# A change to a kernel

A Trainium2 kernel in raw Bass. Each change is traced through the code before it is run; then its result is given, and at the end why.

## The inputs

From the reference program:

~~~python
kernel_name = 'mk_prb_d4_jaxref_r4_7b2543'
~~~

The reference program's inputs, by name, type and shape:

~~~text
L0_attn_x: float32 [1, 2048, 512]
L0_attn_Wq: float32 [512, 512]
L0_attn_bq: float32 [512]
L0_attn_Wk: float32 [512, 512]
L0_attn_bk: float32 [512]
L0_attn_Wv: float32 [512, 512]
L0_attn_bv: float32 [512]
L0_attn_Wg: float32 [512, 512]
L0_attn_bg: float32 [512]
L0_ffn_lut: float32 [16]
L0_ffn_gate_idx: int32 [1376, 512]
L0_ffn_up_idx: int32 [1376, 512]
L0_ffn_down_idx: int32 [512, 1376]
L1_attn_CQ_w: float32 [128, 512]
L1_attn_CQ_b: float32 [128]
L1_attn_CQC_w: float32 [0, 128]
L1_attn_CQC_b: float32 [0]
L1_attn_CQR_w: float32 [128, 512]
L1_attn_CQR_b: float32 [128]
L1_attn_CKV_w: float32 [128, 512]
L1_attn_CKV_b: float32 [128]
L1_attn_CKR_w: float32 [128, 512]
L1_attn_CKR_b: float32 [128]
L1_attn_CKC_w: float32 [0, 128]
L1_attn_CKC_b: float32 [0]
L1_attn_CV_w: float32 [128, 128]
L1_attn_CV_b: float32 [128]
L1_attn_OUT_w: float32 [512, 128]
L1_attn_OUT_b: float32 [512]
L1_ffn_wq_gate: int32 [1408, 512]
L1_ffn_s_gate: float32 [1408]
L1_ffn_wq_up: int32 [1408, 512]
L1_ffn_s_up: float32 [1408]
L1_ffn_wq_down: int32 [512, 1408]
L1_ffn_s_down: float32 [512]
L2_attn_weight_qkv: float32 [1536, 512]
L2_attn_weight_out: float32 [512, 512]
L2_ffn_Wr: float32 [512, 64]
L2_ffn_router_bias: float32 [64]
L2_ffn_Wg: float32 [64, 512, 128]
L2_ffn_Wu: float32 [64, 512, 128]
L2_ffn_Wd: float32 [64, 128, 512]
L2_ffn_Sg: float32 [2, 512, 512]
L2_ffn_Su: float32 [2, 512, 512]
L2_ffn_Sd: float32 [2, 512, 512]
L3_attn_Wq: float32 [512, 512]
L3_attn_bq: float32 [512]
L3_attn_Wk: float32 [512, 512]
L3_attn_bk: float32 [512]
L3_attn_Wv: float32 [512, 512]
L3_attn_bv: float32 [512]
L3_attn_Wo: float32 [512, 512]
L3_attn_bo: float32 [512]
L3_ffn_W_gate: float32 [16, 512]
L3_ffn_W_qkv: float32 [1536, 512]
~~~

## The kernel

This version passes the check below. Parts that the changes do not touch are left out, as marked.

~~~python
import numpy as np
import concourse.bass as bass
from concourse import mybir
from contextlib import ExitStack
F32, BF16, I32, U32 = mybir.dt.float32, mybir.dt.bfloat16, mybir.dt.int32, mybir.dt.uint32
ALU = mybir.AluOpType
ACT = mybir.ActivationFunctionType
X_AXIS = mybir.AxisListType.X
P = 128
T = 2048
D = 512
C = D // P
TB = 512
NB = T // TB
TT = T // P
TPB = TB // P
# ... lines 17 to 27 left out
NEG = -3.0e38
BANKS = 8
class Tally:
    def __init__(self, nc, ctx, name, base=0):
        self.sem = ctx.enter_context(nc.semaphore(name))
        self.base = base
class Chain:
    def __init__(self, tally):
        self.tally, self.engine, self.n = tally, None, 0
    def start(self, engine, passed=0):
        self.engine, self.at, self.n = engine, self.tally.base + passed, 0
    def link(self, ins):
        ins.then_inc(self.tally.sem, 1)
        self.n += 1
        self.engine.wait_ge(self.tally.sem, self.at + self.n)
    def mark(self, ins):
        ins.then_inc(self.tally.sem, 1)
        self.n += 1
class Groups:
    def __init__(self, core, kinds, blocks=NB):
        self.kinds, self.core, self.blocks = kinds, core, blocks
        self.total = {e: kinds.count(e) for e in "av"}
        self.filled0 = core.filled.base
        self.base = {"a": core.emptied_a.base, "v": core.emptied_v.base}
# ... lines 52 to 56 left out
    def wait_emptied(self, eng, b, g):
        e = self.kinds[g]
        tally = self.core.emptied_a if e == "a" else self.core.emptied_v
        eng.wait_ge(tally.sem, self.base[e] + b * self.total[e] + self.kinds[:g + 1].count(e))
    def wait_filled(self, eng, b, g):
        eng.wait_ge(self.core.filled.sem, self.filled0 + b * len(self.kinds) + g + 1)
    def wait_block(self, eng, b):
        eng.wait_ge(self.core.emptied_v.sem, self.base["v"] + b * self.total["v"])
    def close(self):
        self.core.filled.base += self.blocks * len(self.kinds)
        self.core.emptied_a.base += self.blocks * self.total["a"]
        self.core.emptied_v.base += self.blocks * self.total["v"]
class Core:
    def __init__(self, nc, ctx, io):
        self.nc, self.io = nc, io
        def sb(name, shape, dt=F32):
            return ctx.enter_context(nc.sbuf_tensor(name, shape, dt))
# ... lines 74 to 80 stand in the diff
        self.ps = ctx.enter_context(nc.psum_tensor("ps", [P, BANKS, 512], F32))
        def tally(name, base=0):
            return Tally(nc, ctx, name, base)
        self.loaded = tally("loaded")
        self.stored = tally("stored", 1)
        self.const = tally("const")
        self.filled = tally("filled")
        self.emptied_a = tally("emptied_a", 1)
        self.emptied_v = tally("emptied_v", 1)
        self.v_chain, self.a_chain = tally("v_chain"), tally("a_chain")
        self.ln_mean, self.ln_centred, self.ln_squared = tally("ln_mean"), tally("ln_centred"), tally("ln_squared")
        self.ln_var, self.ln_std, self.ln_rstd, self.xn_ready = (
            tally("ln_var"), tally("ln_std"), tally("ln_rstd"), tally("xn_ready"))
        self.split_a, self.split_v = tally("split_a"), tally("split_v")
class Norm:
    def __init__(self, core, ctx, layer):
        self.core, self.layer = core, layer
        nc = core.nc
        def sb(name, shape):
            return ctx.enter_context(nc.sbuf_tensor(f"{name}{layer}", shape, F32))
# ... lines 101 to 105 left out
    def count(self, b):
        return NB * (self.layer - self.core.start) + b + 1
# ... lines 108 to 118 left out
    def scalar(self, act, b):
# ... lines 120 to 123 left out
        act.activation(self.std[:, :], k.ps[:, 1, :], ACT.Sqrt, bias=k.eps[:, 0:1]).then_inc(k.ln_std.sem, 1)
    def vector(self, dve, b):
        k = self.core
        dve.wait_ge(k.ln_mean.sem, self.count(b))
        dve.tensor_tensor(self.xc[:, :, :], k.x[:, :, bass.ds(b * TB, TB)],
                          k.ps[:, 0, :].unsqueeze(1).to_broadcast([P, C, TB]), ALU.subtract)\
           .then_inc(k.ln_centred.sem, 1)
        dve.wait_ge(k.ln_std.sem, self.count(b))
        dve.reciprocal(self.rstd[:, :], self.std[:, :]).then_inc(k.ln_rstd.sem, 1)
        dve.wait_ge(k.ln_rstd.sem, self.count(b))
        dve.wait_ge(k.ln_centred.sem, self.count(b))
        dve.tensor_tensor(self.xn[:, :, :], self.xc[:, :, :],
                          self.rstd[:, :].unsqueeze(1).to_broadcast([P, C, TB]), ALU.mult)\
           .then_inc(k.xn_ready.sem, 1)
def project(pe, out, weights, moving, chunks=C):
    for c in range(chunks):
        m = pe.matmul(out, weights(c), moving(c), start=c == 0, stop=c == chunks - 1)
    return m
def setup(core):
    nc, k = core.nc, core
    with nc.Block() as block:
        @block.sync
        def _(sp):
            for b in range(NB):
                sp.dma_start(k.x[:, :, b * TB:(b + 1) * TB],
                             k.io["xT"].rearrange("(c p) t -> p c t", p=P)[:, :, b * TB:(b + 1) * TB])\
                  .then_inc(k.loaded.sem, 16)
            sp.wait_ge(k.loaded.sem, 16 * NB)
        @block.vector
        def _(dve):
# ... lines 154 to 170 stand in the diff
        eng.dma_start(dst, src).then_inc(core.loaded.sem, 16)
    core.loaded.base += 16 * len(pairs)
def layer0(core):
    nc, k, io = core.nc, core, core.io
    with ExitStack() as ctx:
        def sb(name, shape, dt=F32):
            return ctx.enter_context(nc.sbuf_tensor(name, shape, dt))
        wa = sb("wa", [P, 4, C, D])
        ba = sb("ba", [P, 4, C])
        wf = sb("wf", [P, 24 * PIECE])
        w_gate = wf[:, 0:C * H1].rearrange("p (c n) -> p c n", c=C)
        w_up = wf[:, C * H1:2 * C * H1].rearrange("p (c n) -> p c n", c=C)
        w_down = wf[:, 2 * C * H1:2 * C * H1 + J0 * D].rearrange("p (j n) -> p j n", j=J0)
        loads = [(wa[:, :, :, :], io["L0_w"]), (ba[:, :, :], io["L0_b"])]
# ... lines 185 to 195 left out
        with nc.Block() as block:
            @block.tensor
            def _(pe):
                with pe.Fori(0, NB) as b:
                    grp.wait_block(pe, b)
                    norm.tensor(pe, b)
                    for g in range(4 * C):
                        grp.wait_free(pe, b, g)
                        oc, which = g // 4, g % 4
                        project(pe, k.ps[:, grp.bank(g), :], lambda c: wa[:, which, c, oc * P:(oc + 1) * P],
                                lambda c: norm.xn[:, c, :]).then_inc(k.filled.sem, 1)
                    for j in range(J0):
                        rows = min(P, H0 - j * P)
# ... lines 209 to 214 left out
                    for oc in range(C):
                        grp.wait_free(pe, b, down + oc)
                        for j in range(J0):
                            rows = min(P, H0 - j * P)
# ... lines 219 to 222 left out
            def _(act):
                with act.Fori(0, NB) as b:
                    norm.scalar(act, b)
                    for oc in range(C):
# ... lines 227 to 231 left out
                        act.activation(v_sb[:, oc % 2, :], k.ps[:, grp.bank(4 * oc), :], ACT.Identity,
                                       bias=ba[:, 0, oc:oc + 1]).then_inc(k.emptied_a.sem, 1)
                        grp.wait_filled(act, b, 4 * oc + 2)
                        act.activation(g_sb[:, oc % 2, :], k.ps[:, grp.bank(4 * oc + 2), :], ACT.Sigmoid,
                                       bias=ba[:, 2, oc:oc + 1]).then_inc(k.emptied_a.sem, 1)
                    for j in range(J0):
                        rows = min(P, H0 - j * P)
# ... lines 239 to 245 left out
            def _(dve):
                chain.start(dve)
                chain.link(dve.memset(carry[:, :], 0.0))
                with dve.Fori(0, NB) as b:
                    norm.vector(dve, b)
                    chain.start(dve, 1 + b * per_block)
                    for oc in range(C):
                        grp.wait_filled(dve, b, 4 * oc + 1)
                        grp.wait_emptied(dve, b, 4 * oc)
                        dve.scalar_tensor_tensor(kv[:, :], k.ps[:, grp.bank(4 * oc + 1), :], ba[:, 1, oc:oc + 1],
                                                 v_sb[:, oc % 2, :], ALU.add, ALU.mult).then_inc(k.emptied_v.sem, 1)
# ... lines 257 to 262 left out
                        dve.scalar_tensor_tensor(qg[:, :], k.ps[:, grp.bank(4 * oc + 3), :], ba[:, 3, oc:oc + 1],
                                                 g_sb[:, oc % 2, :], ALU.add, ALU.mult).then_inc(k.emptied_v.sem, 1)
# ... lines 265 to 268 left out
                    for j in range(J0):
                        rows = min(P, H0 - j * P)
# ... lines 271 to 273 left out
                        dve.tensor_tensor(h[0:rows, j, :], k.ps[0:rows, grp.bank(g + 1), :], sg[0:rows, j % 2, :],
                                          ALU.mult).then_inc(k.emptied_v.sem, 1)
# ... lines 276 to 283 left out
def look_up(core, wf, loads):
    nc, k, io = core.nc, core, core.io
    pieces = 24
    with ExitStack() as ctx:
        def sb(name, shape, dt=F32):
            return ctx.enter_context(nc.sbuf_tensor(name, shape, dt))
        table, step = sb("table", [P, LUT]), sb("step", [P, LUT // 2])
# ... lines 291 to 298 left out
        with nc.Block() as block:
            @block.sync
            def _(sp):
# ... lines 302 to 309 left out
                for dst, src in loads:
                    sp.dma_start(dst, src).then_inc(k.loaded.sem, 16)
                sp.wait_ge(k.loaded.sem, k.loaded.base + 16 + 16 * len(loads))
            @block.vector
            def _(dve):
                dve.wait_ge(k.loaded.sem, k.loaded.base + 16)
                pairs = table[:, :].rearrange("p (n two) -> p n two", two=2)
                dve.tensor_tensor(step[:, :], pairs[:, :, 1], pairs[:, :, 0], ALU.subtract).then_inc(k.v_chain.sem, 1)
# ... lines 318 to 337 left out
            def _(act):
                act.wait_ge(k.v_chain.sem, k.v_chain.base + 1)
                with act.Fori(0, pieces // 2) as i:
                    for p in range(2):
                        n = 2 * i + p
                        act.wait_ge(bit0_ready.sem, n + 1)
                        for q in range(8):
                            m = act.activation(cand[:, q, :], bit0[:, p, :], ACT.Identity,
                                               bias=table[:, 2 * q:2 * q + 1], scale=step[:, q:q + 1])
# ... lines 347 to 353 left out
class Split:
    def __init__(self, core, ctx, name, items):
        self.core, self.items = core, items
        nc = core.nc
        self.parts = ctx.enter_context(nc.sbuf_tensor("parts" + name, [P, 2, 3, TB], BF16))
# ... lines 359 to 369 left out
    def scalar_1(self, act, b, i, src, scale, rows=P):
        self.wait_free(act, b, i)
        act.activation(self.parts[0:rows, i % 2, 0, :], src, ACT.Copy, scale=scale)\
           .then_inc(self.core.split_a.sem, 1)
    def vector_1(self, dve, b, i, src, scale, rows=P):
        dve.wait_ge(self.core.split_a.sem, self.a0 + self.step(b, i) + 1)
        dve.scalar_tensor_tensor(self.rest[0:rows, i % 2, :], src, scale, self.parts[0:rows, i % 2, 0, :],
                                 ALU.mult, ALU.subtract).then_inc(self.core.split_v.sem, 1)
    def scalar_2(self, act, b, i, rows=P):
        act.wait_ge(self.core.split_v.sem, self.v0 + self.step(b, i) + 1)
        act.activation(self.parts[0:rows, i % 2, 1, :], self.rest[0:rows, i % 2, :], ACT.Copy)\
           .then_inc(self.core.split_a.sem, 1)
    def vector_2(self, dve, b, i, rows=P):
        dve.wait_ge(self.core.split_a.sem, self.a0 + self.step(b, i) + 2)
        dve.tensor_tensor(self.parts[0:rows, i % 2, 2, :], self.rest[0:rows, i % 2, :],
                          self.parts[0:rows, i % 2, 1, :], ALU.subtract).then_inc(self.core.split_v.sem, 1)
    def store(self, sp, b, i, dst, rows=P, after=0):
        if after is not None:
            sp.wait_ge(self.core.split_v.sem, self.v0 + self.step(b, i + after) + 2)
        sp.dma_start(dst[:, :, bass.ds(b * TB, TB)].rearrange("a r t -> r a t"),
                     self.parts[0:rows, i % 2, :, :]).then_inc(self.stored[i % 2].sem, 16)
    def wait_done(self, act, b, i):
        act.wait_ge(self.core.split_v.sem, self.v0 + self.step(b, i) + 1)
    def wait_stores(self, sp):
        for n in range(2):
            sp.wait_ge(self.stored[n].sem, 16 * NB * self.per_buffer[n] + 1)
# ... lines 396 to 583 stand in the diff
        def sb(name, shape, dt=F32):
            return ctx.enter_context(nc.sbuf_tensor(name, shape, dt))
        v_all = sb("v1_all", [P, TT, P])
        with ExitStack() as inner:
            layer1_blocks(core, inner, v_all)
        attention(core, "1", 8, 16, io["q1_parts"], io["k1_parts"], v_all, io["o1"])
        w_out, b_out = sb("w_out1", [P, 1, D]), sb("b_out1", [P, C])
        project_out(core, ctx, "1", io["o1"], None, w_out, b_out,
                    [(w_out[:, 0, :], io["L1_out_w"]), (b_out[:, :], io["L1_out_b"])])
def project_out(core, ctx, name, heads_out, added, weights, bias, loads, result=None):
    nc, k = core.nc, core
    chunks = weights.shape[1]
    o_in = ctx.enter_context(nc.sbuf_tensor("o_in" + name, [P, 2, chunks, TB], F32))
    a_in = ctx.enter_context(nc.sbuf_tensor("a_in" + name, [P, 2, C, TB], F32)) if added is not None else None
    arrived = [Tally(nc, ctx, f"o_arrived{name}{n}") for n in range(2)]
    per = 2 if added is not None else 1
# ... lines 600 to 602 left out
    with nc.Block() as block:
        @block.sync
        def _(sp):
            load(sp, core, loads)
            def fetch(b, p):
                sp.dma_start(o_in[:, p, :, :], heads_out.rearrange("(c p) t -> p c t", p=P)
                             [:, :, bass.ds(b * TB, TB)]).then_inc(arrived[p].sem, 16)
                if added is not None:
                    sp.dma_start(a_in[:, p, :, :], added.rearrange("(c p) t -> p c t", p=P)
                                 [:, :, bass.ds(b * TB, TB)]).then_inc(arrived[p].sem, 16)
# ... lines 613 to 616 left out
            if result is not None:
# ... lines 618 to 621 left out
                sp.wait_ge(k.stored.sem, k.stored.base + 16 * NB)
        @block.tensor
        def _(pe):
            pe.wait_ge(k.loaded.sem, k.loaded.base)
            for b in range(NB):
                grp.wait_block(pe, b)
                pe.wait_ge(arrived[b % 2].sem, 16 * per * (b // 2 + 1))
                for oc in range(C):
                    project(pe, k.ps[:, grp.bank(oc), :], lambda c: weights[:, c, oc * P:(oc + 1) * P],
                            lambda c: o_in[:, b % 2, c, :], chunks).then_inc(k.filled.sem, 1)
        @block.vector
        def _(dve):
            dve.wait_ge(k.loaded.sem, k.loaded.base)
            for b in range(NB):
                chain.start(dve, b * per_chain)
                for oc in range(C):
                    xs = k.x[:, oc, b * TB:(b + 1) * TB]
                    if added is not None:
                        dve.wait_ge(arrived[b % 2].sem, 16 * per * (b // 2 + 1))
# ... lines 641 to 677 left out
def layer1_blocks(core, ctx, v_all):
    nc, k, io = core.nc, core, core.io
    def sb(name, shape, dt=F32):
        return ctx.enter_context(nc.sbuf_tensor(name, shape, dt))
# ... lines 682 to 709 left out
    with nc.Block() as block:
# ... lines 711 to 745 left out
        def _(act):
            with act.Fori(0, NB) as b:
                grp.wait_block(act, b)
                act.dma_start(wave[:, :, :], io["L1_wave"][:, :, bass.ds(b * TB, TB)]).then_inc(wave_in.sem, 16)
                norm.scalar(act, b)
                for n, g in enumerate((Q, K_)):
                    grp.wait_filled(act, b, g)
                    act.activation(plain[:, n, :], k.ps[:, grp.bank(g), :], ACT.Identity,
                                   bias=bp[:, 2 * n:2 * n + 1]).then_inc(k.emptied_a.sem, 1)
# ... lines 755 to 757 left out
                for n in range(2):
                    act.wait_ge(k.v_chain.sem, chain.tally.base + b * per_block + 2 * n + 2)
# ... lines 760 to 771 left out
        def _(dve):
            split.prime(dve)
            with dve.Fori(0, NB) as b:
# ... lines 775 to 777 left out
                for n, (g, r) in enumerate(((Q, RQ), (K_, RK))):
# ... lines 779 to 784 left out
                    dve.wait_ge(k.v_chain.sem, chain.at + chain.n)
# ... lines 786 to 796 left out
                for j in range(J1):
# ... lines 798 to 800 left out
                    dve.scalar_tensor_tensor(h[:, j, :], k.ps[:, grp.bank(g + 1), :], s_hid[:, 1, j:j + 1],
                                             sg[:, j % 2, :], ALU.mult, ALU.mult).then_inc(k.emptied_v.sem, 1)
                for oc in range(C):
                    grp.wait_filled(dve, b, DOWN + oc)
                    xs = k.x[:, oc, bass.ds(b * TB, TB)]
                    dve.scalar_tensor_tensor(xs, k.ps[:, grp.bank(DOWN + oc), :], s_down[:, oc:oc + 1], xs,
                                             ALU.mult, ALU.add).then_inc(k.emptied_v.sem, 1)
# ... lines 808 to 810 left out
def layer2(core):
    nc, k, io = core.nc, core, core.io
    with ExitStack() as ctx:
        def sb(name, shape, dt=F32):
            return ctx.enter_context(nc.sbuf_tensor(name, shape, dt))
        rows = sb("rows", [P, TT, D])
# ... lines 817 to 825 left out
def layer2_blocks(core, ctx, rows, logits):
    nc, k, io = core.nc, core, core.io
    def sb(name, shape, dt=F32):
        return ctx.enter_context(nc.sbuf_tensor(name, shape, dt))
# ... lines 830 to 919 left out
def route(core, ctx, logits, slot_in, slot_out, share):
    nc, k, io = core.nc, core, core.io
    def sb(name, shape, dt=F32):
        return ctx.enter_context(nc.sbuf_tensor(name, shape, dt))
    E, PAD = EXPERTS, 8
    TAKEN, NONE = -7.0, -5.0
    row = sb("row", [P, 4, TT])
    expd = sb("expd", [P, TT, E])
    score = sb("score", [P, TT, E + PAD])
# ... lines 929 to 931 left out
    before = sb("before", [P, TT, E])
    place = sb("place", [P, TT, E])
    which, one, got = sb("which", [P, 1, E]), sb("one", [P, TT, E]), sb("got", [P, 4, TT])
# ... lines 935 to 1020 left out
def experts(core, ctx, rows, slot_in, slot_out, share):
    nc, k, io = core.nc, core, core.io
    def sb(name, shape, dt=F32):
        return ctx.enter_context(nc.sbuf_tensor(name, shape, dt))
# ... lines 1025 to 1034 left out
    with nc.Block() as block:
# ... lines 1036 to 1046 left out
        def _(sp):
            sp.wait_ge(y_filled.sem, 2)
            with sp.Fori(0, EXPERTS // 2) as it:
                for p in range(2):
# ... lines 1051 to 1055 left out
                    sp.dma_start(xe[:, p, :], io["slots_x"][bass.ds(e * CAP, CAP), :]).then_inc(w_in[p].sem, 16)
        @block.tensor
        def _(pe):
            with pe.Fori(0, EXPERTS // 2) as it:
                for p in range(2):
                    e = 2 * it + p
                    pe.wait_ge(w_in[p].sem, 32 * (it + 1))
# ... lines 1063 to 1075 left out
        def _(act):
            with act.Fori(0, EXPERTS // 2) as it:
                for p in range(2):
# ... lines 1079 to 1082 left out
                    act.wait_ge(y_out[p].sem, 16 * it + 1)
                    act.activation(ye[:, p, :], k.ps[:, 6 + p, :], ACT.Copy).then_inc(y_copied.sem, 1)
                    act.wait_ge(y_copied.sem, e + 3)
                    act.dma_start(io["slots_y"][bass.ds(e * CAP, CAP), :], ye[:, p, :]).then_inc(y_out[p].sem, 16)
# ... lines 1087 to 1089 left out
        def _(dve):
            with dve.Fori(0, EXPERTS // 2) as it:
                for p in range(2):
# ... lines 1093 to 1098 left out
                    dve.tensor_tensor(he[:, p, :], k.ps[:, 4 + p, 0:P], ge[:, p, :], ALU.mult).then_inc(h_done.sem, 1)
# ... lines 1100 to 1102 left out
    with nc.Block() as block:
# ... lines 1104 to 1119 left out
        def _(dve):
            for t in range(TT):
# ... lines 1122 to 1125 left out
                dve.tensor_scalar(a, res[:, t % 2, 0, :], share[:, 0, t:t + 1], None, ALU.mult).then_inc(summed.sem, 1)
# ... lines 1127 to 1161 left out
def layer3(core):
    nc, k, io = core.nc, core, core.io
    with ExitStack() as ctx:
        def sb(name, shape, dt=F32):
            return ctx.enter_context(nc.sbuf_tensor(name, shape, dt))
        v_all = sb("v3_all", [P, TT, D])
# ... lines 1168 to 1175 left out
def layer3_blocks(core, ctx, v_all, v_one):
    nc, k, io = core.nc, core, core.io
    def sb(name, shape, dt=F32):
        return ctx.enter_context(nc.sbuf_tensor(name, shape, dt))
    HEADS, DH = 16, 32
# ... lines 1181 to 1194 left out
    prob, left = sb("gprob3", [P, TPB, HEADS + 8]), sb("gleft3", [P, TPB, HEADS + 8])
# ... lines 1196 to 1202 left out
    order = ["p0", "p1", "p2", "p3", "r0", "r1", "p4", "p5", "r2", "r3", "p6", "p7", "r4", "r5", "gate", "r6", "r7"]
    order += [f"{n}{t}" for t in range(TPB) for n in "kv"]
    order += [f"f{n}" for n in range(C)] + ["kT"] + [f"V{t}" for t in range(TPB)]
    at = {n: g for g, n in enumerate(order)}
# ... lines 1207 to 1209 left out
    with nc.Block() as block:
        def choose(dve, b):
# ... lines 1212 to 1215 left out
            dve.tensor_tensor(gate[:, :, :], logits, gsum[:, :].unsqueeze(2).to_broadcast([P, TPB, HEADS]),
                              ALU.subtract).then_inc(k.emptied_v.sem, 1)
# ... lines 1218 to 1225 left out
            dve.wait_ge(k.v_chain.sem, chain.at + chain.n)
# ... lines 1227 to 1230 left out
            dve.wait_ge(k.v_chain.sem, chain.at + chain.n)
# ... lines 1232 to 1235 left out
        def _(sp):
# ... lines 1237 to 1239 left out
            with sp.Fori(0, NB) as b:
                for n in range(8):
                    dst = io["q3_parts"] if n % 2 == 0 else io["k3_parts"]
# ... lines 1243 to 1248 left out
        def _(pe):
            pe.wait_ge(k.loaded.sem, k.loaded.base)
            with pe.Fori(0, NB) as b:
                grp.wait_block(pe, b)
                norm.tensor(pe, b)
                for g, name in enumerate(order):
# ... lines 1255 to 1261 left out
                    elif name[0] == "r":
                        grp.wait_emptied(pe, b, at[f"p{n}"])
# ... lines 1264 to 1281 left out
        def _(act):
            with act.Fori(0, NB) as b:
                grp.wait_block(act, b)
                act.dma_start(wave[:, :, :], io["L3_wave"][:, :, bass.ds(b * TB, TB)]).then_inc(wave_in.sem, 16)
                norm.scalar(act, b)
                def take(n):
                    g = at[f"p{n}"]
                    if n >= 4:
                        grp.wait_emptied(act, b, at[f"r{n - 4}"])
                    grp.wait_filled(act, b, g)
                    act.activation(plain[:, n % 4, :], k.ps[:, grp.bank(g), :], ACT.Identity,
                                   bias=ba[:, n % 2, n // 2:n // 2 + 1]).then_inc(k.emptied_a.sem, 1)
                def parts(n):
# ... lines 1295 to 1299 left out
                for n in range(8):
# ... lines 1301 to 1304 left out
                    if n == 5:
                        grp.wait_emptied(act, b, at["gate"])
                        act.activation(gexp[:, :, :], gate[:, :, :], ACT.Exp).then_inc(g_exp.sem, 1)
                for n in range(C):
                    g = at[f"f{n}"]
                    grp.wait_filled(act, b, g)
                    act.activation(fq[:, n % 2, :], k.ps[:, grp.bank(g), :], ACT.Copy).then_inc(k.emptied_a.sem, 1)
# ... lines 1312 to 1314 left out
                grp.wait_filled(act, b, at["kT"])
                act.activation(kT[:, :], k.ps[0:DH, grp.bank(at["kT"]), :], ACT.Copy).then_inc(k.emptied_a.sem, 1)
                grp.wait_emptied(act, b, at["kT"])
# ... lines 1318 to 1320 left out
        def _(dve):
# ... lines 1322 to 1326 left out
            with dve.Fori(0, NB) as b:
# ... lines 1328 to 1330 left out
                for n in range(8):
                    grp.wait_emptied(dve, b, at[f"p{n}"])
# ... lines 1333 to 1338 left out
                    dve.wait_ge(k.v_chain.sem, chain.at + chain.n)
# ... lines 1340 to 1345 left out
                for t in range(TPB):
                    for u, name in enumerate("kv"):
                        g = at[f"{name}{t}"]
                        grp.wait_filled(dve, b, g)
                        dve.tensor_tensor(prod[:, :].rearrange("p (h d) -> p h d", d=DH),
                                          k.ps[:, grp.bank(g), :].rearrange("p (h d) -> p h d", d=DH),
                                          pick[:, u, t, :].unsqueeze(2).to_broadcast([P, HEADS, DH]), ALU.mult)\
                           .then_inc(k.emptied_v.sem, 1)
                        grp.wait_emptied(dve, b, g)
                        dst = k_one[:, t:t + 1, :] if u == 0 else v_one[:, bass.ds(b * TPB + t, 1), :]
                        chain.link(dve.tensor_reduce(dst.rearrange("p a d -> p (a d)"),
                                                     prod[:, :].rearrange("p (h d) -> p d h", d=DH), X_AXIS, ALU.add))
                dve.memset(gsum[:, 0:1], 0.0).then_inc(k_ready.sem, 1)
                for n in range(C):
                    split.vector_1(dve, b, 8 + n, fq[:, n % 2, :], SCALE)
                    split.vector_2(dve, b, 8 + n)
                split.vector_1(dve, b, 12, kT[:, :], 1.0, DH)
                split.vector_2(dve, b, 12, DH)
                for t in range(TPB):
                    g = at[f"V{t}"]
                    grp.wait_filled(dve, b, g)
                    dve.tensor_tensor(v_all[:, bass.ds(b * TPB + t, 1), :].rearrange("p a d -> p (a d)"),
                                      k.ps[:, grp.bank(g), :], bv[:, :], ALU.add).then_inc(k.emptied_v.sem, 1)
                assert chain.n == per_block, chain.n
    grp.close()
    split.close()
    k.v_chain.base += 2 + NB * per_block
def program(nc, io, upto=4, start=0):
    def scratch(name, shape, dt=BF16):
        io[name] = nc.dram_tensor(name, shape, dt, kind="Internal").ap()
    scratch("q1_parts", (3, P, T))
    scratch("k1_parts", (3, P, T))
    scratch("slots_x", (SLOTS, D), F32)
    scratch("slots_y", (SLOTS, D), F32)
    for n in "34":
        scratch(f"q{n}_parts", (3, D, T))
        scratch(f"k{n}_parts", (3, D if n == "3" else 32, T))
        scratch("o" + n, (D, T), F32)
    scratch("o1", (P, T), F32)
    with ExitStack() as ctx:
        core = Core(nc, ctx, io)
        core.start = start
        setup(core)
        clear_slots(core)
        for n, layer in enumerate((layer0, layer1, layer2, layer3)):
            if start <= n < upto:
                layer(core)
        if upto < 4:
# ... lines 1394 to 1401 left out
def columns(v):
    return np.ascontiguousarray(v.reshape(-1, P).T)
def chunked(w):
    o, i = w.shape
    return np.ascontiguousarray(w.T.reshape(i // P, P, o).transpose(1, 0, 2))
# ... lines 1407 to 1456 left out
def kernel(**inputs):
# ... lines 1458 to 1461 left out
    io = {n[3:]: nc.dram_tensor(n, v.shape, mybir.dt.from_np(v.dtype), kind="ExternalInput").ap()
          for n, v in arrays.items()}
    io["out"] = nc.dram_tensor("out", (D, T), F32, kind="ExternalOutput").ap()
# ... lines 1465 to 1467 left out
~~~

## The check

Each version is built for the chip and then run in the instruction-level simulator with its race detector on. The run must end, and the outputs must be finite and agree with the reference within bounds. A version can fail by a data race, a semaphore race, a deadlock, NaN or inf, wrong values, a read of memory that it has not written, or a refusal by the build. The simulator fills memory that was never written with NaN and refuses most reads of bytes that still belong to an earlier tile.

## Change 1, to the kernel above

~~~diff
--- before.py
+++ after.py
@@ -74,7 +74,7 @@
         self.x = sb("x", [P, C, T])
         self.ident = sb("ident", [P, P])
         self.ident_b = sb("ident_b", [P, P], BF16)
-        self.mask_b = sb("mask_b", [P, P], BF16)
+        self.mask_b, self.maskT_b = sb("mask_b", [P, P], BF16), sb("maskT_b", [P, P], BF16)
         self.mean_w = sb("mean_w", [P, P])
         self.ones = sb("ones", [P, TB])
         self.eps = sb("eps", [P, 1])
@@ -154,17 +154,20 @@
             dve.memset(k.mean_w[:, :], 1.0 / D).then_inc(k.emptied_v.sem, 1)
             dve.memset(k.ones[:, :], 1.0).then_inc(k.emptied_a.sem, 1)
             dve.memset(k.eps[:, :], EPS).then_inc(k.stored.sem, 1)
-            dve.wait_ge(k.const.sem, 4)
+            dve.wait_ge(k.const.sem, 6)
             dve.tensor_copy(k.ident_b[:, :], k.ident[:, :]).then_inc(k.const.sem, 1)
         @block.gpsimd
         def _(pool):
             pool.memset(k.ident[:, :], 0.0).then_inc(k.const.sem, 1)
             pool.memset(k.mask_b[:, :], 0.0).then_inc(k.const.sem, 1)
-            pool.wait_ge(k.const.sem, 2)
+            pool.memset(k.maskT_b[:, :], 0.0).then_inc(k.const.sem, 1)
+            pool.wait_ge(k.const.sem, 3)
             pool.affine_select(out=k.ident[:, :], in_=k.ident[:, :], compare_op=ALU.not_equal, fill=1.0,
                                base=0, pattern=[[-1, P]], channel_multiplier=1).then_inc(k.const.sem, 1)
             pool.affine_select(out=k.mask_b[:, :], in_=k.mask_b[:, :], compare_op=ALU.is_ge, fill=NEG,
                                base=0, pattern=[[-1, P]], channel_multiplier=1).then_inc(k.const.sem, 1)
+            pool.affine_select(out=k.maskT_b[:, :], in_=k.maskT_b[:, :], compare_op=ALU.is_ge, fill=NEG,
+                               base=0, pattern=[[1, P]], channel_multiplier=-1).then_inc(k.const.sem, 1)
     k.loaded.base += 16 * NB
 def load(eng, core, pairs):
     for dst, src in pairs:
@@ -396,188 +399,231 @@
     def close(self):
         self.core.split_a.base += 2 * NB * self.items
         self.core.split_v.base += 2 * NB * self.items
-def banks_of(i):
-    return -(-(i + 1) // 4)
-def score_bank(i):
-    return {1: i % 4, 2: 2 * (i % 2)}.get(banks_of(i), 0)
-def overlapping(i):
-    def mine(e):
-        return set(range(score_bank(e), score_bank(e) + banks_of(e)))
-    return max([e for e in range(i) if mine(e) & mine(i)], default=-1)
+def key_chunks():
+    return [(qb, j) for qb in range(NB) for j in range(TPB * (qb + 1))]
+def max_pieces():
+    return [(i, a, min(a + 1024, (i + 1) * P)) for i in range(TT) for a in range(0, (i + 1) * P, 1024)]
 def attention(core, name, heads, dh, q_parts, k_parts, v_all, out, shared=False):
     nc, k = core.nc, core
     passes = 2 if dh == 32 else 1
-    assert 8 * dh == P * passes
-    chunks = [(i, c) for i in range(TT) for c in range(banks_of(i))]
-    by_a = [c < (banks_of(i) + 1) // 2 for i, c in chunks]
-    NC, NA = len(chunks), sum(by_a)
-    NV = NC - NA
+    order_q, order_k = (0, 0, 1, 1, 0, 2), (0, 1, 0, 1, 2, 0)
+    M_ROW = 6 * dh % P
+    MAX_ROWS = P if passes == 2 else 6 * dh
+    chunks, pieces = key_chunks(), max_pieces()
+    NC, NM = len(chunks), len(pieces) + 1
     RING = 4
-    assert NC % RING == 0 and not by_a[-1] and not by_a[-2]
+    LOADS = 12
+    assert NC % RING == 0 and len(pieces) % 2 == 0
+    OP = 32
     with ExitStack() as ctx:
         def sb(nm, shape, dt=F32):
             return ctx.enter_context(nc.sbuf_tensor(nm + name, shape, dt))
         def tally(nm, base=0):
             return Tally(nc, ctx, nm + name, base)
         qs, ks = sb("qs", [P, 2, passes, T], BF16), sb("ks", [P, 2, passes, T], BF16)
-        vh = None if shared else sb("vh", [P, 2, TT, dh])
-        prob, turned_sb = sb("prob", [P, 2, T]), sb("turned_sb", [P, RING, 512])
-        top, total, inv = sb("top", [P, 2, TT]), sb("total", [P, 2, TT]), sb("inv", [P, 2, TT])
-        o_sb = sb("o_sb", [dh, 2, T])
+        vh = sb("vh", [P, 1 if shared else 2, TT, 64])
+        expT = sb("expT", [P, RING, TB])
+        part_max, neg_max = sb("part_max", [P, TT, 2]), sb("neg_max", [P, TT])
+        m_parts, m_rest = sb("m_parts", [TT, 3, P], BF16), sb("m_rest", [TT, P])
+        rec, o_sb = sb("rec", [dh, 2, TB]), sb("o_sb", [dh, 2, T])
         free_note = sb("free_note", [1, 8])
         qk_in = [tally(f"qk_in{n}") for n in range(2)]
-        v_in = None if shared else tally("v_in")
-        scored, top_ready, exp_done = tally("scored", 2 * TT), tally("top_ready"), tally("exp_done", 1)
-        inv_done, scaled, turned = tally("inv_done"), tally("scaled"), tally("turned")
-        copied_a, copied_v = tally("copied_a"), tally("copied_v", 2)
-        used = tally("used", NC + RING)
-        o_copied = tally("o_copied", 2)
+        m_in = [tally(f"m_in{n}") for n in range(2)]
+        v_in = tally("v_in")
+        max_filled, max_emptied = tally("max_filled"), tally("max_emptied")
+        neg_ready, m_split = tally("neg_ready"), tally("m_split")
+        scored, exp_done = tally("scored"), tally("exp_done", 2)
+        used = tally("used", RING)
+        rec_done, o_done = tally("rec_done"), tally("o_done", 2)
         o_stored = [tally(f"o_stored{n}", 1) for n in range(2)]
-        def wait_copied(eng, h, t):
-            tl, per, mine = (copied_a, NA, True) if by_a[t] else (copied_v, NV, False)
-            eng.wait_ge(tl.sem, tl.base + (h if t >= 0 else h - 1) * per
-                        + sum(f == mine for f in by_a[:t % NC + 1]))
-        def chunk_range(i):
-            return range(chunks.index((i, 0)), chunks.index((i, 0)) + banks_of(i))
-        def scores(i):
-            return k.ps[:, score_bank(i):score_bank(i) + banks_of(i), :].rearrange("p a n -> p (a n)")\
-                [:, 0:(i + 1) * P]
-        def tiles_of(t):
-            i, c = chunks[t]
-            return range(4 * c, min(4 * c + 4, i + 1))
-        def copy_chunk(eng, h, t):
-            width = P * len(tiles_of(t))
-            eng.wait_ge(used.sem, NC * h + t + 1 + NC)
-            eng.wait_ge(turned.sem, NC * h + t + 1)
-            src, dst = k.ps[:, 4 + t % 2, 0:width], turned_sb[:, t % RING, 0:width]
-            if by_a[t]:
-                eng.activation(dst, src, ACT.Copy).then_inc(copied_a.sem, 1)
-            else:
-                eng.tensor_copy(dst, src).then_inc(copied_v.sem, 1)
+        ready = tally("ready")
+        def max_bank(n):
+            return 4 + 2 * (n % 2)
+        def bank_of(t):
+            return t % 2
+        steps = {8 + n: n for n in range(len(pieces))}
+        steps[36] = len(pieces)
+        def span(t):
+            qb, j = chunks[t]
+            return slice(max(0, j - TPB * qb) * P, TB)
+        def last_chunk(qb):
+            return chunks.index((qb, TPB * (qb + 1) - 1))
+        def walk(eng, head):
+            with eng.Fori(0, heads // 2 - 1) as it:
+                for p in range(2):
+                    head(2 * it + p, p, it, True)
+            for p in range(2):
+                head(heads - 2 + p, p, heads // 2 - 1, p == 0)
         with nc.Block() as block:
             @block.gpsimd
             def _(pool):
-                for n, tl in enumerate((scored, exp_done, copied_v, used, o_copied, *o_stored)):
+                for n, tl in enumerate((exp_done, used, o_done, *o_stored)):
                     pool.memset(free_note[:, n:n + 1], 0.0).then_inc(tl.sem, tl.base)
+                pool.memset(vh[:, :, :, dh:64], 1.0).then_inc(ready.sem, 1)
+                pool.memset(part_max[:, :, 1:2], NEG).then_inc(ready.sem, 1)
+                pool.memset(ks[M_ROW // 32 * 32:, :, passes - 1, :], 1.0).then_inc(ready.sem, 1)
                 if shared:
+                    pool.tensor_copy(vh[:, 0, :, 0:dh], v_all[:, :, :]).then_inc(v_in.sem, 1)
                     return
-                with pool.Fori(0, heads // 2) as it:
+                for h in range(2):
+                    pool.tensor_copy(vh[:, h, :, 0:dh], v_all[:, :, h * dh:(h + 1) * dh]).then_inc(v_in.sem, 1)
+                with pool.Fori(1, heads // 2) as it:
                     for p in range(2):
                         h = 2 * it + p
-                        pool.wait_ge(used.sem, NC * h + RING)
-                        pool.tensor_copy(vh[:, p, :, :], v_all[:, :, bass.ds(h * dh, dh)]).then_inc(v_in.sem, 1)
+                        pool.wait_ge(used.sem, NC * h + (RING - NC))
+                        pool.tensor_copy(vh[:, p, :, 0:dh], v_all[:, :, bass.ds(h * dh, dh)]).then_inc(v_in.sem, 1)
             @block.sync
             def _(sp):
-                with sp.Fori(0, heads // 2) as it:
-                    for p in range(2):
-                        h = 2 * it + p
-                        sp.wait_ge(scored.sem, TT * h + TT)
-                        for parts, dst, same, order in ((q_parts, qs, False, (0, 0, 1, 1, 0, 1, 2, 2)),
-                                                        (k_parts, ks, shared, (0, 1, 0, 1, 2, 2, 0, 1))):
-                            for n, which in enumerate(order):
-                                at, ps_ = n * dh % P, n * dh // P
-                                rows = slice(0, dh) if same else bass.ds(h * dh, dh)
-                                sp.dma_start(dst[at:at + dh, p, ps_, :], parts[which, rows, :])\
-                                  .then_inc(qk_in[p].sem, 16)
+                def fetch(h, p):
+                    for parts, dst, same, order in ((q_parts, qs, False, order_q), (k_parts, ks, shared, order_k)):
+                        for n, which in enumerate(order):
+                            at, s = n * dh % P, n * dh // P
+                            rows = slice(0, dh) if same else bass.ds(h * dh, dh)
+                            sp.dma_start(dst[at:at + dh, p, s, :], parts[which, rows, :]).then_inc(qk_in[p].sem, 16)
+                def put_max(h, p, it):
+                    sp.wait_ge(m_split.sem, 4 * h + 4)
+                    for n in range(3):
+                        sp.dma_start(qs[M_ROW + n:M_ROW + n + 1, p, passes - 1, :].rearrange("a (t n) -> a t n", t=TT),
+                                     m_parts[:, n, :].unsqueeze(0)).then_inc(m_in[p].sem, 16)
+                sp.wait_ge(ready.sem, 3)
+                for h in range(2):
+                    fetch(h, h)
+                put_max(0, 0, 0)
+                def head(h, p, it, more):
+                    if more:
+                        put_max(h + 1, 1 - p, None)
+                    if not isinstance(h, int):
+                        sp.wait_ge(used.sem, NC * h + (NC + RING))
+                        fetch(h + 2, p)
+                    sp.wait_ge(o_done.sem, 4 * h + 6)
+                    sp.dma_start(out[bass.ds(h * dh, dh), :], o_sb[:, p, :]).then_inc(o_stored[p].sem, 16)
+                walk(sp, head)
+                for p in range(2):
+                    sp.wait_ge(o_stored[p].sem, 16 * (heads // 2) + 1)
             @block.tensor
             def _(pe):
-                def score(h, p, i):
-                    pe.wait_ge(exp_done.sem, TT * h + 1 + overlapping(i) + 1)
-                    if i == 0:
-                        pe.wait_ge(qk_in[p].sem, 16 * 16 * (it + 1))
-                    for c in range(banks_of(i)):
-                        width = min(512, (i + 1) * P - 512 * c)
-                        bank, last = score_bank(i) + c, c == banks_of(i) - 1
-                        if last:
+                def max_piece(h, p, n, first):
+                    if n >= 2:
+                        pe.wait_ge(max_emptied.sem, NM * h + (n - 1))
+                    elif not first:
+                        pe.wait_ge(max_emptied.sem, NM * h)
+                    if n == len(pieces):
+                        pe.wait_ge(neg_ready.sem, h + 1)
+                        pe.transpose(k.ps[0:TT, max_bank(n), 0:P], neg_max[:, :], k.ident[:, :])\
+                          .then_inc(max_filled.sem, 1)
+                        return
+                    if n == 0:
+                        pe.wait_ge(qk_in[p].sem, (h // 2 + 1) * (16 * LOADS) if isinstance(h, int)
+                                   else h_half(h, p) * (16 * LOADS) + 16 * LOADS)
+                    i, a, b = pieces[n]
+                    for c in range(a, b, 512):
+                        width, bank = min(512, b - c), max_bank(n) + (c - a) // 512
+                        diagonal = b == (i + 1) * P and c + 512 >= b
+                        if diagonal:
                             pe.matmul(k.ps[:, bank, width - P:width], k.ident_b[:, :], k.mask_b[:, :],
                                       start=True, stop=False, skip_group_check=True)
-                        for s in range(passes):
-                            m = pe.matmul(k.ps[:, bank, 0:width], qs[:, p, s, i * P:(i + 1) * P],
-                                          ks[:, p, s, 512 * c:512 * c + width], start=s == 0 and not last,
-                                          stop=s == passes - 1, skip_group_check=True)
+                        m = pe.matmul(k.ps[:, bank, 0:width], qs[0:MAX_ROWS, p, 0, i * P:(i + 1) * P],
+                                      ks[0:MAX_ROWS, p, 0, c:c + width], start=not diagonal, stop=True,
+                                      skip_group_check=True)
+                    m.then_inc(max_filled.sem, 1)
+                def h_half(h, p):
+                    return halves[0]
+                def score(h, p, t):
+                    qb, j = chunks[t]
+                    pe.wait_ge(exp_done.sem, NC * h + t + 1)
+                    cols, bank = span(t), bank_of(t)
+                    diagonal = j >= TPB * qb
+                    if diagonal:
+                        pe.matmul(k.ps[:, bank, cols.start:cols.start + P], k.ident_b[:, :], k.maskT_b[:, :],
+                                  start=True, stop=False, skip_group_check=True)
+                    for s in range(passes):
+                        K = P if s < passes - 1 else M_ROW + 3
+                        m = pe.matmul(k.ps[:, bank, cols], ks[0:K, p, s, j * P:(j + 1) * P],
+                                      qs[0:K, p, s, qb * TB + cols.start:(qb + 1) * TB],
+                                      start=s == 0 and not diagonal, stop=s == passes - 1, skip_group_check=True)
                     m.then_inc(scored.sem, 1)
-                def turn(h, t):
-                    i, c = chunks[t]
-                    if c == 0:
-                        pe.wait_ge(scaled.sem, TT * h + i + 1)
-                    wait_copied(pe, h, t - 2)
-                    for n, kt in enumerate(tiles_of(t)):
-                        m = pe.transpose(k.ps[:, 4 + t % 2, n * P:(n + 1) * P],
-                                         prob[:, i % 2, kt * P:(kt + 1) * P], k.ident[:, :])
-                    m.then_inc(turned.sem, 1)
                 def weigh(h, p, t):
-                    i, c = chunks[t]
-                    if t == 0 and not shared:
+                    qb, j = chunks[t]
+                    if j == 0:
+                        pe.wait_ge(o_done.sem, 4 * h + qb + 1)
+                    pe.wait_ge(exp_done.sem, NC * h + t + 3)
+                    pe.matmul(k.ps[0:64, 2 + qb % 2, span(t)], vh[:, 0 if shared else p, j, :],
+                              expT[:, t % RING, span(t)], start=j == 0, stop=j >= TPB * qb, skip_group_check=True)\
+                      .then_inc(used.sem, 1)
+                halves = [0]
+                pe.wait_ge(ready.sem, 3)
+                pe.wait_ge(v_in.sem, 1 if shared else 2)
+                pe.wait_ge(exp_done.sem, 2)
+                for n in range(NM):
+                    max_piece(0, 0, n, True)
+                def head(h, p, it, more):
+                    pe.wait_ge(m_in[p].sem, 48 * it + 48)
+                    if not shared and not isinstance(h, int):
                         pe.wait_ge(v_in.sem, h + 1)
-                    if i % 4 == 0 and c == 0:
-                        pe.wait_ge(o_copied.sem, 4 * h + i // 4 + 1)
-                    wait_copied(pe, h, t)
-                    for n, kt in enumerate(tiles_of(t)):
-                        m = pe.matmul(k.ps[0:dh, 6 + i // 4 % 2, i % 4 * P:(i % 4 + 1) * P],
-                                      v_all[:, kt, :] if shared else vh[:, p, kt, :],
-                                      turned_sb[:, t % RING, n * P:(n + 1) * P],
-                                      start=kt == 0, stop=kt == i)
-                    m.then_inc(used.sem, 1)
-                pe.wait_ge(exp_done.sem, 1)
-                with pe.Fori(0, heads // 2) as it:
-                    for p in range(2):
-                        h = 2 * it + p
-                        for i in range(TT + 1):
-                            if i < TT:
-                                score(h, p, i)
-                            if i >= 1:
-                                for t in chunk_range(i - 1):
-                                    turn(h, t)
-                                    if t >= 1:
-                                        weigh(h, p, t - 1)
-                        weigh(h, p, NC - 1)
+                    elif not shared:
+                        pe.wait_ge(v_in.sem, h + 1)
+                    halves[0] = it + p
+                    for t in range(NC):
+                        score(h, p, t)
+                        if more and t in steps:
+                            max_piece(h + 1, 1 - p, steps[t], False)
+                        if t >= 1:
+                            weigh(h, p, t - 1)
+                    weigh(h, p, NC - 1)
+                walk(pe, head)
             @block.scalar
             def _(act):
-                with act.Fori(0, heads // 2) as it:
-                    for p in range(2):
-                        h = 2 * it + p
-                        for i in range(TT + 1):
-                            if i >= 1:
-                                for t in chunk_range(i - 1):
-                                    if by_a[t]:
-                                        copy_chunk(act, h, t)
-                            if i < TT:
-                                act.wait_ge(top_ready.sem, TT * h + i + 1)
-                                act.activation(prob[:, i % 2, 0:(i + 1) * P], scores(i), ACT.Exp,
-                                               bias=top[:, p, i:i + 1], accum_out=total[:, p, i:i + 1])\
-                                   .then_inc(exp_done.sem, 1)
-                            if i in (5, 9, 13, TT):
-                                qb = (i - 2) // 4
-                                if qb == 0:
-                                    act.wait_ge(o_stored[p].sem, 16 * it + 1)
-                                act.wait_ge(used.sem, NC * (h + 1) + RING + chunk_range(4 * qb + 3)[-1] + 1)
-                                act.activation(o_sb[:, p, qb * 512:(qb + 1) * 512],
-                                               k.ps[0:dh, 6 + qb % 2, :], ACT.Copy).then_inc(o_copied.sem, 1)
-                        act.wait_ge(o_copied.sem, 4 * (h + 1) + 2)
-                        act.dma_start(out[bass.ds(h * dh, dh), :], o_sb[:, p, :]).then_inc(o_stored[p].sem, 16)
-                for p in range(2):
-                    act.wait_ge(o_stored[p].sem, 16 * (heads // 2) + 1)
+                def head(h, p, it, more):
+                    for t in range(NC):
+                        act.wait_ge(used.sem, NC * h + t + 1)
+                        act.wait_ge(scored.sem, NC * h + t + 1)
+                        act.activation(expT[:, t % RING, span(t)], k.ps[:, bank_of(t), span(t)], ACT.Exp)\
+                           .then_inc(exp_done.sem, 1)
+                walk(act, head)
             @block.vector
             def _(dve):
-                with dve.Fori(0, heads // 2) as it:
-                    for p in range(2):
-                        h = 2 * it + p
-                        for i in range(TT + 1):
-                            if i < TT:
-                                dve.wait_ge(scored.sem, TT * (h + 2) + i + 1)
-                                dve.tensor_reduce(top[:, p, i:i + 1], scores(i), X_AXIS, ALU.max, negate=True)\
-                                   .then_inc(top_ready.sem, 1)
-                            if i >= 1:
-                                for t in chunk_range(i - 1):
-                                    if not by_a[t]:
-                                        copy_chunk(dve, h, t)
-                            if i < TT:
-                                dve.wait_ge(exp_done.sem, TT * h + i + 2)
-                                dve.reciprocal(inv[:, p, i:i + 1], total[:, p, i:i + 1]).then_inc(inv_done.sem, 1)
-                                dve.wait_ge(inv_done.sem, TT * h + i + 1)
-                                row = prob[:, i % 2, 0:(i + 1) * P]
-                                dve.tensor_scalar(row, row, inv[:, p, i:i + 1], None, ALU.mult)\
-                                   .then_inc(scaled.sem, 1)
+                def take_max(h, n):
+                    dve.wait_ge(max_filled.sem, NM * h + n + 1)
+                    if n < len(pieces):
+                        i, a, b = pieces[n]
+                        src = k.ps[:, max_bank(n):max_bank(n) + 2, :].rearrange("p a n -> p (a n)")[:, 0:b - a]
+                        dve.tensor_reduce(part_max[:, i, a // 1024:a // 1024 + 1], src, X_AXIS, ALU.max)\
+                           .then_inc(max_emptied.sem, 1)
+                        if n == len(pieces) - 1:
+                            dve.wait_ge(max_emptied.sem, NM * h + n + 1)
+                            dve.tensor_reduce(neg_max[:, :], part_max[:, :, :], X_AXIS, ALU.max, negate=True)\
+                               .then_inc(neg_ready.sem, 1)
+                        return
+                    src = k.ps[0:TT, max_bank(n), 0:P]
+                    dve.tensor_copy(m_parts[:, 0, :], src).then_inc(m_split.sem, 1)
+                    dve.wait_ge(m_split.sem, 4 * h + 1)
+                    dve.tensor_tensor(m_rest[:, :], src, m_parts[:, 0, :], ALU.subtract).then_inc(m_split.sem, 1)
+                    dve.wait_ge(m_split.sem, 4 * h + 2)
+                    dve.tensor_copy(m_parts[:, 1, :], m_rest[:, :]).then_inc(m_split.sem, 1)
+                    dve.wait_ge(m_split.sem, 4 * h + 3)
+                    dve.tensor_tensor(m_parts[:, 2, :], m_rest[:, :], m_parts[:, 1, :], ALU.subtract)\
+                       .then_inc(m_split.sem, 1)
+                    dve.wait_ge(m_split.sem, 4 * h + 4)
+                    dve.memset(free_note[:, 6:7], 0.0).then_inc(max_emptied.sem, 1)
+                def divide(h, p, it, qb):
+                    dve.wait_ge(used.sem, NC * h + (RING + last_chunk(qb) + 1))
+                    if qb == 0:
+                        dve.wait_ge(o_stored[p].sem, 16 * it + 1)
+                    dve.reciprocal(rec[:, qb % 2, :], k.ps[OP:OP + dh, 2 + qb % 2, :]).then_inc(rec_done.sem, 1)
+                    dve.wait_ge(rec_done.sem, 4 * h + qb + 1)
+                    dve.tensor_tensor(o_sb[:, p, qb * TB:(qb + 1) * TB], k.ps[0:dh, 2 + qb % 2, :],
+                                      rec[:, qb % 2, :], ALU.mult).then_inc(o_done.sem, 1)
+                dve.wait_ge(ready.sem, 3)
+                for n in range(NM):
+                    take_max(0, n)
+                def head(h, p, it, more):
+                    ends = {last_chunk(qb) + 1: qb for qb in range(NB)}
+                    for t in range(NC + 1):
+                        if more and t in steps:
+                            take_max(h + 1, steps[t])
+                        if t in ends:
+                            divide(h, p, it, ends[t])
+                walk(dve, head)
 def layer1(core):
     nc, k, io = core.nc, core, core.io
     with ExitStack() as ctx:
~~~

### Trace

1. Hunks in order. (a) `Core` gains `maskT_b`, [P, P] BF16, 256 B a partition. (b) `setup` adds a third pool memset and a third `affine_select`; the `const` waits go from 2 to 3 and from 4 to 6. (c) `attention` is rewritten: scores are now formed transposed (keys on partitions), a row maximum is found one head ahead, split into three BF16 parts and sent by DMA into rows `M_ROW..M_ROW+2` of `qs`, and the row sum comes from ones columns in `vh`. PSUM: banks 0-1 scores, 2-3 output, 4-7 maxima. New semaphores are `m_in`, `max_filled`, `max_emptied`, `neg_ready`, `m_split`, `rec_done`, `o_done`, `ready`. `prob`, `turned_sb`, `top`, `total`, `inv` and their tallies go.

2. Constants. Pool increments `const` three times, then `pool.wait_ge(k.const.sem, 3)`, then three more. The vector engine's wait for 6 needs all six, so `ident` is finished before `ident_b` is copied. `maskT_b` keeps 0 where column - partition >= 0 and fills NEG where key > query, which is the causal mask for transposed scores. Any further wait on `const` would be in omitted lines.

3. Shapes. `NC` = 4+8+12+16 = 40; pieces = 8 + 16 = 24, `NM` = 25; steps are t = 8..31 and 36, all below 40. With dh 16: `M_ROW` = 96, `MAX_ROWS` = 96, K = 99. With dh 32: 192 % 128 = 64, pass 1 has K = 67, pass 0 has 128 rows. The six fetched products fill rows 0..95, or pass 0 fully and pass 1 rows 0..63. The ones memset of `ks` starts at 96 or 64, so it touches no fetched row. Rows above K are never read.

4. Space. For dh 16 the removed buffers hold about 26.4 KiB and the new ones 8 (`vh`) + 8 (`expT`) + 4 (`rec`) + about 1.5 KiB. The total shrinks; the dh 32 and shared cases shrink too.

5. Score and exp ring. `score(t)` waits `exp_done` >= 40h+t+1; with base 2 that is exps through t-2, the last user of bank t%2. `weigh(t)` waits 40h+t+3, exps through t. ACT waits `used` >= 40h+t+1; base 4 makes that weighs through t-4, the last reader of ring slot t%4. At h=0, t=0 the waits are 1, 3 and 1; at t=39, 40, 42 and 40. Could a PE increment satisfy ACT's early `used` wait in place of pool's? The first weigh needs exp 0, which itself follows ACT's wait, so only pool's 4 can.

6. Accumulation flags. On a diagonal chunk the mask matmul has `start=True` over 128 columns, clearing the bank's bits; the next matmul without start adds there and overwrites the rest, as the Trainium skill's PSUM page describes. Output bank 2+qb%2: j = 0 always has span 0:512, even for qb = 0, so its start covers the whole range before narrower accumulations. Good on every qb.

7. Output banks. `weigh` at j = 0 waits `o_done` >= 4h+qb+1: qb 0 and 1 of head 0 use pool's 2; qb 2 needs 3, so divide 0 is finished. Next head qb 0 needs 4h+5, divides 0..2. `divide` waits `used` for its last chunk: 8, 16, 28, 44 for head 0. `rec[qb % 2]` is rewritten only after such a weigh, hence after the multiply that read it. Reading `ps[32:32+dh]` gets sums: `vh[..., dh:64]` is 1.0, so output rows dh..63 all hold the sum. Each VectorE instruction has one PSUM tensor input.

8. Max pipeline. Piece n>=2 waits `max_emptied` >= 25h+n-1, which frees the bank pair of n-2; n=0 waits 25h, all of the previous head including the closing memset. Piece 24 needs 25h+23, so bank 4 is free of piece 22, and `neg_ready` h+1. `part_max` column 1 is never written by heads for i<8; the pool memset to NEG covers it and DVE waits `ready` >= 3. The max uses fewer products than the score for dh 32 or drops terms for dh 16; any nearby value only shifts exp, and the quotient is unchanged.

9. Is `m_parts` overwritten while the DMA of the previous head reads it? DVE's split for h+1 follows `max_filled` 25(h+1)+25, issued by PE after `pe.wait_ge(m_in[p].sem, 48 * it + 48)` for head h. That wait closes it: three DMAs of 16 give 48 per head per buffer.

10. `qs` and `ks` reuse. `fetch(h + 2, p)` waits `used` >= 40h+44, all weighs of head h, and PE matmuls complete in program order, so its scores are finished. The maximum row for buffer 1-p is written only after `m_split`, which follows PE maxima issued after head h-1's scores. `qk_in` thresholds: 12 DMAs = 192; `halves[0] = it + p` equals (h+1)//2, so h+1 = 1 waits 192 and h+1 = 2 waits 384. The tail with integer h gives the same formula.

11. Deadlock check. SP in head h waits `m_split` of h+1 (t=36 of head h), then `used`, then fetches h+2; PE needs that fetch at t=8 of head h+1. At t=12 DVE takes piece 4, then divides qb 1; PE issues piece 4 before `weigh(11)`, neither blocks the other. The tail has `more` false for the last head, so no unmatched put or take remains. Pool's copy for h>=2 waits `used` >= 40h-36, the end of head h-2, and PE waits `v_in` h+1. `o_stored` is waited at 16it+1 before `o_sb` is rewritten, and SP waits the final totals.

12. Source operand of the new DMA: `m_parts[:, n, :].unsqueeze(0)` reads as [1, 16, 128], with the sixteen partitions in the second dim. The DMA page warns that a non-leading SBUF dim stepping partitions mis-addresses on the chip. Here the leading dim is only a size-1 one; whether that dim is dropped so that partitions lead again is not shown by the printed lines. If it were read literally, the run would go past row 0's 768 B into neighbours. The destination is one partition with contiguous 2048 elements, which is legal, and the counts match. This stays the one doubt.

13. Weighing. Every wait count and buffer turn closes, and no build or order fault appears. The riskiest new access is the maximum-row DMA: its ordering is closed by the `m_in` wait in step 9, while its address form is unsettled; a failure there would be stray reads of unwritten bytes. The forecast is that the version passes.

Verdict before the run: it passes the check (chance of passing: 75 in 100).

### Result

The version was refused by the build.

~~~text
ValueError: I-1925: neuron-cc cannot compile the DMA traced at kernel.py:486. Its source access pattern on m_parts1 is [[1, 1], [384, 16], [1, 128]] ([step, count] in elements, after Bass reshaped it to match the other side), starting at element 0. Dim 0 has a step of 1, but dim 0 on SB visits partitions, which are 384 elements apart in this tensor. To stay inside one partition, make that partition dim 0 with a count of 1 and put the steps in later dims, for example tile[p : p + 1, :].rearrange("o (a b) -> o a b", b=...). To visit several partitions, step a multiple of 384 elements, or issue one DMA for each step of dim 0.
  line 1512, in kernel: result = run_bass_kernel_spmd(nc, [arrays], core_ids=[0]).results[0]["out"]
~~~

## Trying a fix

Step 12 raised this fault. The message's [[1, 1], [384, 16], [1, 128]] is `m_parts[:, n, :].unsqueeze(0)`: `unsqueeze(0)` leads with step 1, count 1, putting the sixteen partitions (row 3 x 128 = 384 elements) second. One transfer per source partition cures it.

~~~diff
--- before.py
+++ after.py
@@ -484,6 +484,7 @@
                     sp.wait_ge(m_split.sem, 4 * h + 4)
                     for n in range(3):
-                        sp.dma_start(qs[M_ROW + n:M_ROW + n + 1, p, passes - 1, :].rearrange("a (t n) -> a t n", t=TT),
-                                     m_parts[:, n, :].unsqueeze(0)).then_inc(m_in[p].sem, 16)
+                        for t in range(TT):
+                            sp.dma_start(qs[M_ROW + n:M_ROW + n + 1, p, passes - 1, t * P:(t + 1) * P],
+                                         m_parts[t:t + 1, n, :]).then_inc(m_in[p].sem, 16)
                 sp.wait_ge(ready.sem, 3)
                 for h in range(2):
@@ -558,5 +559,5 @@
                     max_piece(0, 0, n, True)
                 def head(h, p, it, more):
-                    pe.wait_ge(m_in[p].sem, 48 * it + 48)
+                    pe.wait_ge(m_in[p].sem, 48 * TT * it + 48 * TT)
                     if not shared and not isinstance(h, int):
                         pe.wait_ge(v_in.sem, h + 1)
~~~

Both sides of each transfer are now one partition and 128 contiguous elements. A head sends 3 x 16 = 48 transfers, adding 768 to `m_in[p]`; the new wait asks for 768 * it + 768, so the ordering of step 9 stands. No buffer grows. The risks are the larger number of short transfers, the higher semaphore values, and a second fault that the early refusal hid, above all in the new PSUM reads and the maximum pipeline. Chance of passing: 77 in 100.

The patched version failed with a data race.

~~~text
RaceCondition: Serialization hazard (Pool instruction with Q7 core 6 writing SBUF partitions 96-111 then Pool instruction with Q7 core 0 writing SBUF partitions 96-111): the earlier instruction is Pool instruction #19 and engine Pool is only synchronized with Pool instructions through #12 when the current instruction issues; two Q7 cores both reading, or both writing, the same 16 SBUF partitions at the same time can corrupt data and hang the Pool engine (seen on trn2 hardware). Make the Pool engine wait for the earlier instruction's completion before it issues the current one.
Earlier instruction:
I-1858 :  PL Memset out=[dt.float32@part_max1_set+1:[[32, 128], [2, 16]]] mode=Const constant=4284592614  update:S[ready1]++1
Current instruction:
I-1859 :  PL Memset out=[dt.bfloat16@ks1_set+393216:[[4096, 32], [1, 4096]]] mode=Const constant=16256  update:S[ready1]++1
~~~

### A second try, on top of the first

The first fault is gone: the build accepts the DMAs, and the run reaches a race that the refusal hid. I-1858, `pool.memset(part_max[:, :, 1:2], NEG)`, starts at partition 0, so core 6 serves 96-111. I-1859, the `ks` memset, starts at `M_ROW // 32 * 32` = 96, so there core 0 serves the same sixteen. Nothing makes Pool wait between them; the message shows it synchronized only through #12. The change added both lines. The `vh` memset before them has the same clash, and so has the `pool.tensor_copy` into `vh` after them, in the shared and the other branch. With the `ks` memset left on Pool in this place, a repair must separate it on both sides. Waiting for `ready` 2 completes the two full-height memsets, and waiting for 3 completes `ks` before either copy.

~~~diff
--- before.py
+++ after.py
@@ -462,5 +462,7 @@
                 pool.memset(vh[:, :, :, dh:64], 1.0).then_inc(ready.sem, 1)
                 pool.memset(part_max[:, :, 1:2], NEG).then_inc(ready.sem, 1)
+                pool.wait_ge(ready.sem, 2)
                 pool.memset(ks[M_ROW // 32 * 32:, :, passes - 1, :], 1.0).then_inc(ready.sem, 1)
+                pool.wait_ge(ready.sem, 3)
                 if shared:
                     pool.tensor_copy(vh[:, 0, :, 0:dh], v_all[:, :, :]).then_inc(v_in.sem, 1)
~~~

All three increments of `ready` come from Pool, and each wait follows the increments it counts, so neither wait can deadlock. Every other Pool instruction printed in `attention` starts at partition 0 and keeps one core per sixteen partitions. No buffer or other threshold changes. The remaining risk is a later fault: the run stopped in Pool's opening lines of the first attention, before the maximum pipeline and the divisions were shown to work. Chance of passing: 76 in 100.

The patched version passed the check.

The pass confirms that the split copies give right values and that the Pool hazard on each side of the `ks` memset is gone in the simulator; the patched version was not run on a chip. The patch cures both faults. The waits for 2 and 3 were tested together, so neither is proven alone. It gives up the overlap of Pool's opening instructions around the `ks` memset, and three row copies a head become 48. The printed lines show no further place to mend.

## Why change 1 failed

The message states the deciding rule: on SBUF, dim 0 of a DMA's access pattern visits partitions. The Trainium skill's DMA page gives the same basis, that partitions come from dim 0 only. Before the change `attention` had no copy that gathered partitions into a row: its DMAs moved head rows with the partitions leading on the SBUF side.

The second fault has another rule. Two Q7 cores must not both read, or both write, the same 16 partitions at once, and in a Pool compute instruction the cores are counted from the start partition of the operand. The skill's GPSIMD page adds that consecutive Pool instructions are no barrier between the cores. Before the change Pool's compute instructions in `attention` all started at partition 0, so a given group of partitions always belonged to one core. For dh 32 the new `ks` memset starts at 64, where the same shift arises.

On a chip. The build refuses this version, so no program exists and nothing reaches a chip.

The trace in hindsight. Step 12 reached the right operand and named the right warning, then left open "whether that dim is dropped so that partitions lead again" and let step 13 forecast a pass. That hoped-for normalisation was assumed without support. The printed shape, the call `unsqueeze(0)` and the rule on dim 0 were enough to forecast a failure. The DMA page describes such a pattern as one that builds and then mis-addresses, so it is the message that shows the failure to be a build refusal. Steps 12 and 13 pictured stray reads, where the builder refuses first.

The words of step 13 that "no build or order fault appears" are false on both counts. Step 3 worked out that the ones memset of `ks` starts at 96 or 64, but used this only to show that no fetched row is touched. It did not ask which Q7 core serves those partitions beside the full-height Pool instructions. That order fault showed once the refusal was out of the way.

Step 8 is wrong in one part: the maximum does not drop terms for dh 16. `MAX_ROWS` is 6 × 16 = 96, so it covers all six products; only for dh 32 does it use the first pass, four products out of six. The recounted semaphore values in steps 5, 7, 9 and 10 agree with the code.

To carry over. When a DMA gathers several SBUF partitions into one row, write out [step, count] for the SBUF side: after `unsqueeze(0)` the partition step is no longer in dim 0, and the build refuses it. When two Pool compute instructions start at different partitions, count the cores of each from its own start, and put a wait between them where both read, or both write, the same 16 partitions with different cores.
